# A change to a kernel

A Trainium2 kernel in Tile. Each change is traced through the code before it is run; then its result is given, and at the end why.

## The inputs

From the reference program:

~~~python
kernel_name = 'mk_gps_d2_gnn_r32_340c74'
~~~

The reference program's inputs, by name, type and shape:

~~~text
x: float32 [3125, 256]
src: int32 [50000]
dst: int32 [50000]
edge_attr_2: float32 [50000, 2]
edge_weight: float32 [50000]
L0_gnn_weight: float32 [256, 256]
L0_gnn_bias: float32 [256]
L0_mix_t: float32 [4]
L0_mix_w_qkv: float32 [256, 384]
L0_mix_mem_kv: float32 [2, 4, 32, 4]
L0_mix_w_out: float32 [128, 256]
L0_mix_b_out: float32 [256]
L0_mix_g_out: float32 [256]
L0_mix_g_pre: float32 [256]
L0_ffn_Wr: float32 [256, 8]
L0_ffn_W1s: float32 [256, 1024]
L0_ffn_b1s: float32 [1024]
L0_ffn_W2s: float32 [1024, 256]
L0_ffn_b2s: float32 [256]
L0_ffn_W1p: float32 [8, 256, 1024]
L0_ffn_b1p: float32 [8, 1024]
L0_ffn_W2p: float32 [8, 1024, 256]
L0_ffn_b2p: float32 [8, 256]
L1_gnn_W_forward: float32 [64, 256]
L1_gnn_W_reverse: float32 [64, 256]
L1_gnn_attn_forward: float32 [1, 4, 64]
L1_mix_Wqkv: float32 [1536, 256]
L1_mix_Wout: float32 [256, 512]
L1_mix_bout: float32 [256]
L1_ffn_W_gat: float32 [256, 16]
L1_ffn_att_src: float32 [4, 4]
L1_ffn_att_dst: float32 [4, 4]
L1_ffn_b_gat: float32 [16]
L1_ffn_ln_gamma: float32 [16]
L1_ffn_ln_beta: float32 [16]
L1_ffn_W1: float32 [4, 256, 512]
L1_ffn_b1: float32 [4, 512]
L1_ffn_W2: float32 [4, 512, 256]
L1_ffn_b2: float32 [4, 256]
L1_ffn_edge_index: int32 [2, 32768]
~~~

## The kernel

This version passes the check below. Parts that the changes do not touch are left out, as marked.

~~~python
from contextlib import ExitStack
import concourse.bass as bass
import concourse.tile as tile
from concourse import mybir
from concourse.masks import make_identity
from concourse._compat import with_exitstack
F32 = mybir.dt.float32
F32R = mybir.dt.float32r
I32 = mybir.dt.int32
AF = mybir.ActivationFunctionType
OP = mybir.AluOpType
AX = mybir.AxisListType
PSUM = bass.MemoryType.PSUM
DRAM = bass.MemoryType.DRAM
N = 3125
D = 256
P = 125
NT = 25
CHUNKS = ((0, 4), (4, 4), (8, 4), (12, 4), (16, 3), (19, 3), (22, 3))
E = 50000
GE = 1024
NG = 49
NJ = 8 * NG
LAST = E - (NG - 1) * GE
GROUP = 8
EJ = 256
TABLES = 3
# ... lines 28 to 35 left out
def scatter(nc, table, idx, rows, add=False):
    kw = {"compute_op": OP.add} if add else {}
    return nc.gpsimd.indirect_dma_start(
        out=table, out_offset=bass.IndirectOffsetOnAxis(ap=idx, axis=0),
        in_=rows, in_offset=None, **kw)
def row_bcast(ap, parts):
    return bass.AP(tensor=ap.tensor, offset=ap.offset, ap=[[0, parts], [1, ap.size()]])
def rows_of(table):
    return table.rearrange("(p t) d -> p t d", p=P)
class Kernel:
# ... lines 46 to 49 left out
    def pools(self, c, space=None, **bufs):
        kw = {} if space is None else {"space": space}
        return [c.enter_context(self.tc.tile_pool(name=n, bufs=b, reuse_waits="tile", **kw))
                for n, b in bufs.items()]
    def constants(self):
# ... lines 55 to 57 left out
        for t0, n in CHUNKS:
# ... lines 59 to 63 left out
        self.zrow = self.zeros[:, :D]
        nc.scalar.dma_start(self.xp[P:], self.zrow[P:, None, :].to_broadcast([128 - P, NT, D]))
        self.ident = c.tile([128, 128], F32, name="ident")
        make_identity(nc, self.ident)
        self.spare = c.tile([128, 1], F32, name="spare")
        nc.gpsimd.iota(self.spare, pattern=[[0, 1]], base=N, channel_multiplier=1,
                       allow_small_or_imprecise_dtypes=True)
# ... lines 71 to 101 left out
        self.limits = c.tile([128, 8], F32, name="limits")
# ... lines 103 to 107 left out
        nc.vector.tensor_scalar(self.limits, self.places, 2.0, None, op0=OP.mult)
# ... lines 109 to 113 left out
        self.ones = c.tile([128, 1], F32, name="ones")
# ... lines 115 to 117 left out
        self.cols = c.tile([128, total], F32, name="cols")
        self.col_at = {}
        with self.tc.tile_pool(name="c_s", bufs=1, side="right") as sp, \
                self.tc.tile_pool(name="c_p", bufs=1, space=PSUM) as pp:
            st = sp.tile([total, 128], F32, name="c_st")
# ... lines 123 to 132 left out
    def col(self, name, i):
        j = self.col_at[name] + i
        return self.cols[:, j:j + 1]
# ... lines 136 to 140 left out
    def layernorm(self, pool, psum, tag, xT, xn=None, done=None, newton=None):
        nc = self.nc
        st = pool.tile([P, NT, 6], F32, name="ln_st" + tag)
        mv = pool.tile([P, NT, 2], F32, name="ln_mv" + tag)
        rs = pool.tile([P, NT], F32, name="ln_rs" + tag)
        for c, (t0, n) in enumerate(CHUNKS):
# ... lines 147 to 151 left out
            for i0 in range(0, n, 2):
                m = min(2, n - i0)
                if xn is not None:
                    row = xn[:, t0 + i0:t0 + i0 + m, :]
                else:
                    row = pool.tile([P, 2, D], F32, name="ln_row" + tag, bufs=2)
# ... lines 158 to 161 left out
                pt = psum.tile([128, 2, 2, P], F32, name="ln_pt")
# ... lines 163 to 171 left out
    def inverse_root(self, out, v, scale=1.0, pool=None):
# ... lines 173 to 178 left out
        nc.vector.tensor_scalar(w, v, scale, LN_EPS, op0=OP.mult, op1=OP.add)
        g = pool.tile(list(out.shape), I32, name="nt_g", bufs=2)
        nc.vector.tensor_scalar(g, w.bitcast(I32), 1, None, op0=OP.logical_shift_right)
# ... lines 182 to 191 left out
    def token_matmul(self, out, xT, t, w):
        c, t0 = [(c, t0) for c, (t0, _) in enumerate(CHUNKS) if t0 <= t][-1]
        for k in range(2):
            self.nc.tensor.matmul(out, xT[c][:, k, (t - t0) * P:(t - t0 + 1) * P], w[:, k, :],
                                  start=(k == 0), stop=(k == 1))
    def edge_loads(self, c):
        self.ek = c.enter_context(self.tc.tile_pool(name="edges", bufs=1))
        self.dst = self.edge_column(self.ek, self.a["dst"], I32, "e_dst")
        self.first = self.ek.tile([1, NG], I32, name="e_first")
        v = self.a["dst"]
        self.nc.sync.dma_start(self.first, bass.AP(tensor=v.tensor, offset=v.offset,
                                                   ap=[[0, 1], [GE, NG], [1, 1]]))
    def edge_setup(self):
        nc, tc, a, ek = self.nc, self.tc, self.a, self.ek
        self.wgt = self.edge_column(ek, a["edge_weight"], F32, "e_w")
        self.src = self.edge_column(ek, a["src"], I32, "e_src")
# ... lines 208 to 212 left out
        nc.gpsimd.affine_select(out=self.is_edge, in_=self.is_edge, compare_op=OP.is_gt, fill=0.0, base=E,
                                pattern=[[-GE, NG], [-1, 8]], channel_multiplier=-8)
# ... lines 215 to 217 left out
        self.base_i = ek.tile([1, NG], I32, name="e_base")
        self.lost_i = ek.tile([1, 1], I32, name="e_lost")
        self.sel = ek.tile([128, NG], F32, name="e_sel")
        with tc.tile_pool(name="es", bufs=1, side="right") as w, tc.tile_pool(name="ep", bufs=1, space=PSUM) as pp:
            ff = w.tile([1, NG], F32, name="es_ff")
            nc.vector.tensor_copy(ff, self.first)
            row = w.tile([1, NG + 1], F32, name="es_row")
            nc.vector.memset(row, float(N))
            nc.vector.tensor_tensor_scan(row[:, :NG], ff, ff, 0.0, OP.max, OP.max)
            nc.vector.tensor_copy(self.base_i, row[:, :NG])
            pb = pp.tile([128, NG + 1], F32, name="ep_b")
            nc.tensor.matmul(pb, self.all1[:1, :], row, start=True, stop=True)
            base = w.tile([128, NG + 1], F32, name="es_base")
            nc.vector.tensor_copy(base, pb)
            nc.vector.tensor_sub(self.sel, base[:, 1:], base[:, :NG])
            nc.vector.tensor_scalar(self.sel, self.sel, self.part, None, op0=OP.is_equal)
            df = w.tile([128, NG, 8], F32, name="es_df")
            nc.vector.tensor_copy(df.rearrange("p g i -> p (g i)"), self.dst)
            ok = w.tile([128, NG, 8], F32, name="es_ok")
            rel = self.rel.rearrange("p (g i) -> p g i", i=8)
            shape = [128, NG, 8]
            nc.vector.tensor_tensor(ok, df, base[:, 1:, None].to_broadcast(shape), OP.is_le)
            nc.vector.tensor_sub(df, df, base[:, :NG, None].to_broadcast(shape))
# ... lines 241 to 243 left out
            nc.vector.tensor_scalar(rel, rel, 1.0, None, op0=OP.subtract)
            left = w.tile([128, NJ], F32, name="es_left")
            self.left_of(left, slice(0, NJ))
            n = w.tile([128, 1], F32, name="es_n")
            nc.vector.tensor_reduce(n, left, AX.X, OP.add)
            pn = pp.tile([128, 1], F32, name="ep_n")
            nc.tensor.matmul(pn, self.all1, n, start=True, stop=True)
            nc.vector.tensor_copy(self.lost_i, pn[:1, :])
    def base_of(self, g):
        if g == 0:
            self.users = {}
        with ExitStack() as c:
            if g > 3:
                c.enter_context(self.tc.issue_after(self.users[g - 4]))
            return self.nc.sync.value_load(self.base_i[0:1, g:g + 1], min_val=0, max_val=N - 1)
    def based(self, g, instruction):
        self.users[g] = instruction.ins
    def left_of(self, out, cols):
        nc = self.nc
        nc.vector.tensor_scalar(out, self.rel[:, cols], 0.0, None, op0=OP.is_lt)
        nc.vector.tensor_mul(out, out, self.is_edge[:, cols])
    def edge_column(self, pool, ap, dtype, name, width=1):
        nc = self.nc
        t = pool.tile([128, NG, 8 * width], dtype, name=name)
        nc.gpsimd.memset(t[:, NG - 1, :], 0)
        m = 8 * width
        nc.sync.dma_start(t[:, :NG - 1, :], bass.AP(tensor=ap.tensor, offset=ap.offset,
                                                    ap=[[m, 128], [GE * width, NG - 1], [1, m]]))
        nc.sync.dma_start(t[:LAST // 8, NG - 1, :],
                          bass.AP(tensor=ap.tensor, offset=ap.offset + (NG - 1) * GE * width,
                                  ap=[[m, LAST // 8], [1, m]]))
# ... lines 275 to 305 stand in the diff
        shape = [128, 4, 128]
        self.nc.vector.tensor_tensor(oh, self.lane[:, None, :].to_broadcast(shape),
                                     self.rel[:, j0:j0 + 4, None].to_broadcast(shape), OP.is_equal)
        return oh
    def layer0_mix(self):
# ... lines 311 to 317 stand in the diff
            nc.sync.dma_start(wqkv, a["L0_mix_w_qkv"].rearrange("(k p) m -> p k m", p=128))
            wout = big.tile([128, D], F32, name="wout")
            nc.sync.dma_start(wout, a["L0_mix_w_out"])
            mem = big.tile([128, 2, 4], F32, name="mem")
            for i in range(2):
                nc.sync.dma_start(mem[:, i, :], a["L0_mix_mem_kv"][i].rearrange("h d m -> (h d) m"))
            b_gnn = self.bcast(big, "L0_gnn_bias")
# ... lines 325 to 351 stand in the diff
                b = self.base_of(g)
# ... lines 353 to 367 stand in the diff
                        pm = ps_m.tile([128, 2, D], F32, name="pmsg")
                        v = ed.tile([128, 2, D], F32, name="summed", bufs=4)
                        for q in range(2):
                            nc.tensor.matmul(pm[:, q, :], cw_[:, i + q, :], win, start=True, stop=True)
# ... lines 372 to 386 stand in the diff
                        nc.vector.tensor_scalar(msg[:, 0, :], msg[:, 0, :], wo[:, 8 * g + i:8 * g + i + 1], None,
                                                op0=OP.mult)
                        pm = ps_m.tile([128, D], F32, name="pmsg")
                        nc.tensor.matmul(pm, S[i // 4][:, i % 4, :], msg[:, 0, :], start=True, stop=True)
                        nc.scalar.copy(msg[:, 1, :], pm)
# ... lines 392 to 475 stand in the diff
            with tc.If(n_lost > 0):
                other_edges()
            for t0 in range(0, NT, 2):
                n = min(2, NT - t0)
                s = slice(t0, t0 + n)
                for k, tab in enumerate(tabs):
                    r = ed.tile([P, 2, D], F32, name=("summed", "S", "oh")[k], bufs=4)
                    nc.sync.dma_start(r[:, :n, :], rows_of(tab[:N])[:, s, :])
                    nc.vector.tensor_add(self.x[:, s, :], self.x[:, s, :], r[:, :n, :])
    def before_layer1(self, pool, psum):
        nc, a = self.nc, self.a
        W, HD = 68, 64
        self.att = self.edge_column(self.pre, a["edge_attr_2"], F32, "e_att", 2)
        wtab = self.wtab = self.dram.tile([N + 128, W1], F32, name="wtab")
        with self.tc.issue_after(self.begun.ins):
            nc.sync.dma_start(rows_of(wtab[:N]), self.zeros[:P, None, :].to_broadcast([P, NT, W1]))
            nc.sync.dma_start(wtab[N:], self.zeros)
        wcat = self.wcat = self.pre.tile([128, 2, 2 * W], F32, name="wcat")
        attn = pool.tile([4, HD], F32, name="attn")
        nc.sync.dma_start(attn, a["L1_gnn_attn_forward"][0])
        attnT = pool.tile([HD, 4], F32, name="attnT")
        pt = psum.tile([HD, 4], F32, name="pt")
        nc.tensor.transpose(pt, attn, self.ident[:4, :4])
        nc.vector.tensor_copy(attnT, pt)
        for i, name in enumerate(("L1_gnn_W_forward", "L1_gnn_W_reverse")):
            w = pool.tile([HD, D], F32, name="w_nat")
            nc.sync.dma_start(w, a[name])
            for k in range(2):
                wk_ = w[:, k * 128:(k + 1) * 128]
                pt = psum.tile([128, HD], F32, name="pt")
                nc.tensor.transpose(pt, wk_, self.ident[:HD, :HD])
                nc.vector.tensor_copy(wcat[:, k, i * W:i * W + HD], pt)
                pt = psum.tile([128, 4], F32, name="pt")
                nc.tensor.matmul(pt, wk_, attnT, start=True, stop=True)
                nc.vector.tensor_copy(wcat[:, k, i * W + HD:(i + 1) * W], pt)
    def inverse_norm(self, pool, work, x, tag):
        nc = self.nc
        r = pool.tile([P, NT], F32, name="rn" + tag)
        for t in range(NT):
            sq = work.tile([P, D], F32, name="sq", bufs=2)
            nc.scalar.activation(sq, x[:, t, :], AF.Square, accum_out=r[:, t:t + 1])
        nc.scalar.activation(r, r, AF.Sqrt)
        self.invert_norm(r)
        return r
    def invert_norm(self, r):
        nc = self.nc
        nc.vector.tensor_scalar(r, r, 1e-12, None, op0=OP.max)
        nc.vector.reciprocal(r, r)
        nc.vector.tensor_scalar(r, r, float(D) ** 0.5, None, op0=OP.mult)
    def top_two(self, pool, v, ne, tag, parts=128):
# ... lines 526 to 528 left out
        nc.gpsimd.affine_select(out=tie, in_=tie, compare_op=OP.is_gt, fill=0.0, base=0,
# ... lines 530 to 532 left out
        for t0 in range(0, NT, 5):
            s = slice(t0, t0 + 5)
# ... lines 535 to 539 left out
            nc.vector.tensor_tensor(gt, other, own, OP.is_gt)
            nc.vector.tensor_tensor(eq, other, own, OP.is_equal)
# ... lines 542 to 574 left out
    def layer0_ffn(self):
        nc, tc, a = self.nc, self.tc, self.a
        NE, FC, TS, TILES = 8, 8, 256, 32
        SC = 2 * TILES
        with ExitStack() as c:
            big = c.enter_context(tc.tile_pool(name="f0", bufs=1))
            wp = c.enter_context(tc.tile_pool(name="f0w", bufs=2))
            xp = c.enter_context(tc.tile_pool(name="f0x", bufs=2))
            hp = c.enter_context(tc.tile_pool(name="f0h", bufs=2))
            ps_t = c.enter_context(tc.tile_pool(name="f0pt", bufs=2, space=PSUM))
            ps_h = c.enter_context(tc.tile_pool(name="f0ph", bufs=3, space=PSUM))
            ps_y = c.enter_context(tc.tile_pool(name="f0py", bufs=2, space=PSUM))
            ps_r = c.enter_context(tc.tile_pool(name="f0pr", bufs=1, space=PSUM))
# ... lines 588 to 617 left out
            st = big.tile([128, NT, 6], F32, name="f_st")
# ... lines 619 to 622 left out
                pt = ps_t.tile([128, 2, 2, 128], F32, name="pt")
# ... lines 624 to 632 left out
            for t0 in range(0, NT, 2):
# ... lines 634 to 640 left out
                row = xp.tile([128, 2, D], F32, name="row", bufs=3)
                for i in range(n):
                    nc.scalar.activation(row[:, i, :], self.xp[:, t0 + i, :], AF.Identity,
                                         bias=nb[:, t0 + i:t0 + i + 1], scale=rs[:, t0 + i:t0 + i + 1])
# ... lines 645 to 665 left out
            src, dst = mask, cum
            step = 1
            while step < NT:
                nc.vector.tensor_copy(dst[:, :step, :], src[:, :step, :])
                nc.vector.tensor_add(dst[:, step:, :], src[:, step:, :], src[:, :NT - step, :])
                src, dst = dst, (cu2 if dst is cum else cum)
                step *= 2
            cum = src
            pc = ps_r.tile([128, 2, NE], F32, name="pr")
            nc.tensor.matmul(pc[:, 0, :], self.above, cum[:, NT - 1, :], start=True, stop=True)
            nc.tensor.matmul(pc[:, 1, :], self.all1, cum[:, NT - 1, :], start=True, stop=True)
            cnt = big.tile([128, 2, NE], F32, name="cnt")
# ... lines 678 to 723 left out
            col = big.tile([128, 2, NT], I32, name="slot_c")
# ... lines 725 to 751 left out
                pt = ps_t.tile([NE + 1, 4, 128], F32, name="pt")
                for i in range(n):
                    nc.tensor.transpose(pt[:, i, :], gate[:, t0 + i, :], self.ident)
                gT = xp.tile([NE + 1, 4, 128], F32, name="row", bufs=3)
# ... lines 756 to 758 left out
                    py = ps_y.tile([128, 2, D], F32, name="py")
# ... lines 760 to 765 left out
            def hidden(x, w, n, bias):
# ... lines 767 to 770 left out
                for f0 in range(0, FC, 2):
                    ph = ps_h.tile([128, 2, TS], F32, name="ph")
                    g = hp.tile([128, 2, TS], F32, name="g", bufs=3)
                    for i in range(2):
                        cols = slice((f0 + i) * 128, (f0 + i + 1) * 128)
# ... lines 776 to 788 left out
            def shared(w, t0, n):
                row = xp.tile([128, 2, D], F32, name="row", bufs=3)
# ... lines 791 to 795 left out
                    py = ps_y.tile([128, 2, D], F32, name="py")
# ... lines 797 to 802 left out
            def expert(j):
                e = nc.sync.value_load(exp_i[0:1, j:j + 1], min_val=0, max_val=NE - 1)
                w = weights(e1[bass.ds(e * D, D), :], e2[bass.ds(e * FC * 128, FC * 128), :])
                row = xp.tile([128, 2, D], F32, name="row", bufs=3)
# ... lines 807 to 810 left out
                def rest():
                    py = ps_y.tile([128, 2, D], F32, name="py")
                    y = xp.tile([128, 2, D], F32, name="y")
                    for i in range(2):
                        output(py[:, i, :], h, w[2:], i)
                        nc.scalar.activation(y[:, i, :], py[:, i, :], AF.Copy,
                                             scale=g_slot[:, 2 * j + i:2 * j + i + 1])
# ... lines 818 to 841 left out
    def layer1_mix(self):
        nc, tc, a = self.nc, self.tc, self.a
        W, HD, R = 68, 64, 65
        V = 4 * R
        with ExitStack() as c:
            big, wk, ed = self.pools(c, l1=1, l1w=2, l1e=2)
            att, wcat, wtab, zero = self.att, self.wcat, self.wtab, self.zeros
            tab1 = self.dram.tile([N, 2 * W], F32, name="tab1")
            with ExitStack() as m:
                ps_a, ps_k, ps_c, ps_s, ps_m = self.pools(m, PSUM, l1pa=2, l1pk=2, l1pc=1, l1ps=1, l1pm=2)
                xT = self.chunk_tiles(big, "xT2")
                def table(t0, n):
                    st = self.pre.tile([P, 2, 2 * W], F32, name="t1_st", bufs=4)
                    pm = ps_k.tile([P, 2, 2 * W], F32, name="pk")
# ... lines 856 to 860 left out
                def messages(g):
# ... lines 862 to 865 left out
                    for i in range(8):
                        for k in range(2):
                            part = got[:, i, k * W:(k + 1) * W]
                            nc.scalar.activation(part, part, AF.Copy, scale=att[:, 8 * g + i, k:k + 1])
# ... lines 870 to 873 left out
                def values(pool, msg, ex):
                    v = pool.tile([128, 8, 4, R], F32, name="v1", bufs=2)
                    nc.scalar.copy(v[:, :, :, 0], ex)
# ... lines 877 to 882 left out
                for g in range(NG):
                    msg = messages(g)
                    s = msg[:, :, HD:]
                    if g == NG - 1:
                        nc.vector.tensor_add(s, s, self.penalty[:, :, None].to_broadcast([128, 8, 4]))
                    gm = ed.tile([128, 4], F32, name="gm")
                    nc.vector.tensor_reduce(gm, s.rearrange("p i h -> p h i"), AX.X, OP.max)
                    pt = ps_s.tile([4, 128], F32, name="psm")
                    nc.tensor.transpose(pt, gm, self.ident)
                    last, top = top, ed.tile([4, 1], F32, name="top")
                    nc.vector.tensor_reduce(top, pt, AX.X, OP.max)
# ... lines 894 to 896 left out
                    nc.tensor.transpose(pt, top.to_broadcast([4, 128]), self.ident[:4, :4])
                    last, mx = mx, ed.tile([128, 4], F32, name="mx")
                    nc.vector.tensor_copy(mx, pt)
                    ex = ed.tile([128, 9, 4], F32, name="ex")
                    nc.vector.tensor_sub(ex[:, :8, :], s, mx[:, None, :].to_broadcast([128, 8, 4]))
                    nc.vector.tensor_sub(ex[:, 8, :], mx if last is None else last, mx)
                    nc.scalar.activation(ex, ex, AF.Exp)
                    v = values(ed, msg, ex[:, :8, :])
                    oh = [self.in_window(ed, 8 * g + i) for i in (0, 4)]
                    acc = ps_m.tile([128, 4, R], F32, name="acc")
                    if g:
                        old = ed.tile([128, 4, R], F32, name="old")
                        nc.vector.tensor_mul(old, o[:, :V].rearrange("p (h r) -> p h r", h=4),
                                             ex[:, 8, :, None].to_broadcast([128, 4, R]))
                    for i in range(8):
                        if g and i == 7:
                            nc.tensor.matmul(acc[:1], self.sel[:, g - 1:g], old, start=False, stop=False)
                        nc.tensor.matmul(acc, oh[i // 4][:, i % 4, :], v[:, i, :, :], start=(i == 0), stop=(i == 7))
                    o = ed.tile([128, V + 4], F32, name="o1", bufs=3)
                    nc.scalar.copy(o[:, :V], acc.rearrange("p h r -> p (h r)"))
                    nc.vector.tensor_copy(o[:, V:], mx)
                    b = self.base_of(g)
                    self.based(g, nc.sync.dma_start(wtab[bass.ds(b, 128), :], o))
                self.galerkin(big, wk, ps_a, ps_k, ps_c, xT)
            def other_edges():
                with tc.tile_pool(name="l1o", bufs=1) as op, \
                        tc.tile_pool(name="l1op", bufs=1, space=PSUM) as pp:
                    lost = self.dram.tile([N + 128, V], F32, name="lost")
                    nc.sync.dma_start(rows_of(lost[:N]), zero[:P, None, :V].to_broadcast([P, NT, V]))
                    nc.sync.dma_start(lost[N:], zero[:, :V])
                    dst_f = op.tile([128, NJ], F32, name="e_dstf")
                    nc.vector.tensor_copy(dst_f, self.dst)
                    for g in range(NG):
                        msg = messages(g)
                        cols = slice(8 * g, 8 * g + 8)
                        lo = op.tile([128, 8], F32, name="lo1")
                        self.left_of(lo, cols)
                        ex = op.tile([128, 8, 4], F32, name="ex1")
                        nc.vector.tensor_sub(ex, msg[:, :, HD:], mx[:, None, :].to_broadcast([128, 8, 4]))
                        nc.vector.tensor_scalar(ex, ex, 0.0, None, op0=OP.min)
# ... lines 937 to 943 stand in the diff
                            vo = op.tile([128, V], F32, name="vo", bufs=2)
                            nc.scalar.copy(vo, pm.rearrange("p h r -> p (h r)"))
                            scatter(nc, lost[:], target[:, i:i + 1], vo, add=True)
                    for t in range(NT):
                        r = op.tile([P, V + 4], F32, name="r_w")
                        nc.sync.dma_start(r, rows_of(wtab[:N])[:, t, :])
                        q = op.tile([P, V], F32, name="r_l")
                        nc.sync.dma_start(q, rows_of(lost[:N])[:, t, :])
                        f = op.tile([P, 4], F32, name="r_f")
                        self.relative(f, r[:, V:], mx[:P])
                        rv = r[:, :V].rearrange("p (h r) -> p h r", h=4)
                        nc.vector.tensor_mul(rv, rv, f[:, :, None].to_broadcast([P, 4, R]))
                        nc.vector.tensor_add(r[:, :V], r[:, :V], q)
                        nc.vector.tensor_copy(r[:, V:], mx[:P])
                        nc.sync.dma_start(rows_of(wtab[:N])[:, t, :], r)
            n_lost = nc.values_load(self.lost_i[0:1, 0:1], min_val=0, max_val=E)
            with tc.If(n_lost > 0):
                other_edges()
            for t0, n in CHUNKS:
                s = slice(t0, t0 + n)
                r = ed.tile([P, 4, V + 4], F32, name="r1", bufs=3)
                nc.sync.dma_start(r[:, :n, :], rows_of(wtab[:N])[:, s, :])
                rv = r[:, :n, :V].rearrange("p t (h r) -> p t h r", h=4)
                f = ed.tile([P, 4, 4], F32, name="f1")
                self.relative(f[:, :n, :], r[:, :n, V:], mx[:P, None, :].to_broadcast([P, n, 4]))
                den = ed.tile([P, 4, 4], F32, name="den1")
                nc.vector.tensor_mul(den[:, :n, :], rv[:, :, :, 0], f[:, :n, :])
                nc.vector.tensor_scalar(den[:, :n, :], den[:, :n, :], 1e-10, None, op0=OP.add)
                nc.vector.reciprocal(den[:, :n, :], den[:, :n, :])
                nc.vector.tensor_mul(den[:, :n, :], den[:, :n, :], f[:, :n, :])
                nc.vector.tensor_mul(rv[:, :, :, 1:], rv[:, :, :, 1:],
                                     den[:, :n, :, None].to_broadcast([P, n, 4, HD]))
# ... lines 976 to 978 left out
    def relative(self, f, own, top):
# ... lines 980 to 982 left out
        nc.scalar.activation(f, f, AF.Exp)
    def galerkin(self, big, wk, ps_a, ps_k, ps_c, xT):
# ... lines 985 to 987 left out
        for s in (slice(0, 64), slice(64, 128)):
            nc.gpsimd.memset(less_mean[s, s], -1.0 / 64)
        nc.vector.tensor_add(less_mean, less_mean, self.ident)
        wkv = big.tile([128, 2, 1024], F32, name="wkv")
        for c4 in range(2):
# ... lines 993 to 995 left out
            for k in range(2):
                pt = ps_a.tile([128, 4, 128], F32, name="ln_pt")
# ... lines 998 to 1000 left out
                nc.scalar.copy(wkv[:, k, 512 * c4:512 * c4 + 512],
                               pt.rearrange("p a b -> p (a b)"))
        pc = ps_c.tile([128, 4, 128], F32, name="pdots")
        B = 3
        for t0 in range(0, NT, B):
# ... lines 1006 to 1019 left out
            both = wk.tile([P, B, 8], F32, name="kv_both")
            nc.vector.tensor_mul(both[:, :n, :], var[:, :, 0:8], var[:, :, 8:16])
            for t in range(n):
                nc.vector.tensor_mul(kv[:, t, 8:, :], kv[:, t, 8:, :],
                                     both[:, t, :, None].to_broadcast([P, 8, 64]))
                for hp in range(4):
                    nc.tensor.matmul(pc[:, hp, :],
# ... lines 1027 to 1029 left out
                                     skip_group_check=True)
# ... lines 1031 to 1038 left out
            pt = ps_a.tile([128, 4, 128], F32, name="ln_pt")
# ... lines 1040 to 1043 left out
        for hp in range(4):
            pm = ps_a.tile([128, D], F32, name="ln_pt")
# ... lines 1046 to 1050 left out
        for k in range(2):
            pm = ps_a.tile([128, D], F32, name="ln_pt")
# ... lines 1053 to 1058 left out
        for t in range(NT):
            pm = ps_k.tile([P, D], F32, name="pk")
# ... lines 1061 to 1097 left out
            pt = psum.tile([128, EJ], F32, name="ln_pt")
# ... lines 1099 to 1135 left out
        ends = psum.tile([20, 2, 128], F32, name="ln_pt")
# ... lines 1137 to 1153 left out
    def edge_bounds(self, keep, pool, psum, pair):
# ... lines 1155 to 1158 left out
        row = pool.tile([128, NT + 1], F32, name="row_f")
        hd = pair()[:, 0, :128]
        heads = psum.tile([128, 128], F32, name="pt")
# ... lines 1162 to 1167 left out
        nc.vector.tensor_scalar(row, row, 1.0, 0.0, op0=OP.subtract, op1=OP.max)
        ri = pool.tile([128, NT + 1], I32, name="row_i")
        nc.vector.tensor_copy(ri, row)
        begin = pool.tile([128, NT + 1], F32, name="begin")
# ... lines 1172 to 1178 left out
        nc.vector.scalar_tensor_tensor(begin, row, float(EJ), begin, op0=OP.mult, op1=OP.add)
        start, after = begin[:, :NT], begin[:, 1:]
# ... lines 1181 to 1186 left out
        nc.vector.tensor_scalar(stop, after, 1.0, 0.0, op0=OP.subtract, op1=OP.max)
        self.g_end = keep.tile([128, NT], I32, name="g_end")
        nc.vector.tensor_copy(self.g_end, stop)
        row = pool.tile([128, NT], I32, name="rowi")
        nc.vector.tensor_scalar(row, self.g_end, 8, None, op0=OP.logical_shift_right)
# ... lines 1192 to 1204 left out
    def layer1_ffn(self):
        nc, tc, a = self.nc, self.tc, self.a
        NE, FC, C = 4, 4, 24
        with ExitStack() as c:
            big = c.enter_context(tc.tile_pool(name="f1", bufs=1))
            ga = c.enter_context(tc.tile_pool(name="f1g", bufs=2))
            ps_t = c.enter_context(tc.tile_pool(name="f1pt", bufs=2, space=PSUM))
            ps_h = c.enter_context(tc.tile_pool(name="f1ph", bufs=2, space=PSUM))
            ps_y = c.enter_context(tc.tile_pool(name="f1py", bufs=2, space=PSUM))
            ps_e = c.enter_context(tc.tile_pool(name="f1pe", bufs=1, space=PSUM))
# ... lines 1215 to 1223 left out
            st = big.tile([128, NT, 6], F32, name="f1_st")
# ... lines 1225 to 1228 left out
            def transposed(t0, n):
                row = ga.tile([128, 2, D], F32, name="row")
# ... lines 1231 to 1233 left out
                pt = ps_t.tile([128, 2, 2, 128], F32, name="pt")
# ... lines 1235 to 1258 left out
            first = ga.tile([128, C], F32, name="first", bufs=1)
# ... lines 1260 to 1309 left out
            wk = work.enter_context(tc.tile_pool(name="f1w", bufs=2))
# ... lines 1311 to 1332 left out
            def hidden(e, xh, xl, n):
# ... lines 1334 to 1337 left out
                for f0 in range(0, FC, 2):
                    ph = ps_h.tile([128, 2, 256], F32, name="ph")
                    g = wk.tile([128, 2, 256], F32, name="gel", bufs=2)
                    for i in range(2):
                        def cols(w, k):
# ... lines 1343 to 1345 left out
                        nc.scalar.activation(g[:, i, :m], ph[:, i, :m], AF.Gelu,
                                             bias=self.col("L1_ffn_b1", e * FC + f0 + i))
# ... lines 1348 to 1351 left out
                py = ps_y.tile([128, 2, D], F32, name="py")
# ... lines 1353 to 1398 left out
                pt = ps_t.tile([128, 4, 128], F32, name="pt")
# ... lines 1400 to 1406 left out
    def layer1_gates(self, c, big, ga, ps_t, ps_e, vec, node, states, diff, last):
        nc, tc = self.nc, self.tc
        NE = 4
        sp = c.enter_context(tc.tile_pool(name="f1s", bufs=1))
        d = sp.tile([P, NE - 1, NT, D], F32, name="d")
        for t0, n in CHUNKS:
# ... lines 1413 to 1419 left out
        pt = ps_t.tile([20, 2, 128], F32, name="pt")
# ... lines 1421 to 1443 left out
        pb = ps_t.tile([128, 2, 20], F32, name="pt")
# ... lines 1445 to 1452 left out
        for t0 in range(0, NT, 5):
            pc = ps_e.tile([128, 5, 40], F32, name="pe")
# ... lines 1455 to 1482 left out
        den, agg = tot[:, :, 0:4], tot[:, :, 4:]
# ... lines 1484 to 1508 left out
        for t0, n in CHUNKS:
# ... lines 1510 to 1515 left out
def kernel_body(ctx: ExitStack, tc: tile.TileContext, a, out):
# ... lines 1517 to 1523 left out
    k.pre = edges.enter_context(tc.tile_pool(name="pre", bufs=1, side="right", reuse_waits="tile"))
# ... lines 1525 to 1555 left out
~~~

## The check

Each version is built for the chip and then run in the instruction-level simulator with its race detector on. The run must end, and the outputs must be finite and agree with the reference within bounds. A version can fail by a data race, a semaphore race, a deadlock, NaN or inf, wrong values, a read of memory that it has not written, or a refusal by the build. The simulator fills memory that was never written with NaN and refuses most reads of bytes that still belong to an earlier tile. Tile gives a tile its slot at its first write; tiles of one tag take their slots in the order in which the code first writes them, while other ready work may be reordered; a deadlock over slots is found when the kernel is built.

## Change 1, to the kernel above

~~~diff
--- before.py
+++ after.py
@@ -275,31 +275,34 @@
         if width > 1:
             return t.rearrange("p g (i w) -> p (g i) w", w=width)
         return t.rearrange("p g i -> p (g i)")
-    def same_target(self, pool, psum, ps_name, psum_n, idx_f, j0, n, room=GROUP, bufs=4):
+    def same_target(self, pool, psum, idx, idx_f, row, g, bufs=4):
         nc = self.nc
+        n = GROUP
+        cols = slice(n * g, n * g + n)
         S = []
-        pn = psum_n.tile([128, room, 8], F32, name="pnum")
+        pn = psum.tile([128, n, 8], F32, name="pnum")
+        every = pool.tile([128, GE], I32, name="every", bufs=bufs // 2)
+        m = GE if g < NG - 1 else LAST
+        if m < GE:
+            nc.vector.memset(every[:, m:], 0)
+        nc.sync.dma_start(every[:, :m], bass.AP(tensor=row.tensor, offset=row.offset + g * GE,
+                                                ap=[[0, 128], [1, m]]))
+        every = every.rearrange("p (e i) -> p i e", i=n)
         for i0 in range(0, n, 4):
-            m = min(4, n - i0)
             S.append(pool.tile([128, 4, 128], F32, name="S", bufs=bufs))
-            pt = psum.tile([128, 4, 128], F32, name=ps_name)
-            for i in range(m):
-                j = j0 + i0 + i
-                nc.tensor.transpose(pt[:, i, :], idx_f[:, j:j + 1].to_broadcast([128, 128]), self.ident)
-            nc.vector.tensor_tensor(S[-1][:, :m, :], pt[:, :m, :],
-                                    idx_f[:, j0 + i0:j0 + i0 + m, None].to_broadcast([128, m, 128]), OP.is_equal)
-            for i in range(m):
+            self.same = nc.vector.tensor_tensor(
+                S[-1], every[:, i0:i0 + 4, :],
+                idx[:, n * g + i0:n * g + i0 + 4, None].to_broadcast([128, 4, 128]), OP.is_equal)
+            for i in range(4):
                 nc.tensor.matmul(pn[:, i0 + i, :], S[-1][:, i, :], self.places, start=True, stop=True)
-        more = pool.tile([128, room, 8], F32, name="more", bufs=2)
-        nc.vector.tensor_tensor(more[:, :n, :], pn[:, :n, :],
-                                self.limits[:, None, :].to_broadcast([128, n, 8]), OP.is_gt)
-        cnt = pool.tile([128, room], F32, name="cnt", bufs=2)
-        nc.vector.tensor_reduce(cnt[:, :n], more[:, :n, :], AX.X, OP.max)
-        off = pool.tile([128, room], F32, name="off", bufs=2)
-        nc.vector.scalar_tensor_tensor(off[:, :n], idx_f[:, j0:j0 + n], self.spare, cnt[:, :n],
-                                       op0=OP.subtract, op1=OP.mult)
-        target = pool.tile([128, room], I32, name="target", bufs=3)
-        nc.vector.tensor_sub(target[:, :n], idx_f[:, j0:j0 + n], off[:, :n])
+        more = pool.tile([128, n, 8], F32, name="more", bufs=2)
+        nc.vector.tensor_tensor(more, pn, self.limits[:, None, :].to_broadcast([128, n, 8]), OP.is_gt)
+        cnt = pool.tile([128, n], F32, name="cnt", bufs=2)
+        nc.vector.tensor_reduce(cnt, more, AX.X, OP.max)
+        off = pool.tile([128, n], F32, name="off", bufs=2)
+        nc.vector.scalar_tensor_tensor(off, idx_f[:, cols], self.spare, cnt, op0=OP.subtract, op1=OP.mult)
+        target = pool.tile([128, n], I32, name="target", bufs=3)
+        nc.vector.tensor_sub(target, idx_f[:, cols], off)
         return S, target
     def in_window(self, pool, j0):
         oh = pool.tile([128, 4, 128], F32, name="oh", bufs=4)
@@ -311,7 +314,7 @@
         nc, tc, a = self.nc, self.tc, self.a
         with ExitStack() as c:
             big, ed = self.pools(c, l0=1, l0e=1)
-            ps_t, ps_n, ps_m, ps_a, ps_f, ps_c = self.pools(c, PSUM, l0pt=1, l0pn=1, l0pm=2, l0pa=2, l0pf=1, l0pc=1)
+            ps_n, ps_m, ps_a, ps_f, ps_c = self.pools(c, PSUM, l0pn=1, l0pm=2, l0pa=2, l0pf=2, l0pc=1)
             wg = self.wg
             wgt = self.wgt
             wqkv = big.tile([128, 2, 384], F32, name="wqkv")
@@ -325,27 +328,25 @@
             b_out = self.bcast(big, "L0_mix_b_out")
             g_out = self.bcast(big, "L0_mix_g_out")
             tabs = [self.dram.tile([N + 128, D], F32, name=f"acc0_{k}") for k in range(TABLES)]
-            def begin(k):
+            def begin(k, t0, n):
                 what = self.zrow[:P] if k < TABLES - 1 else b_gnn
-                nc.sync.dma_start(rows_of(tabs[k][:N]), what[:, None, :].to_broadcast([P, NT, D]))
-                nc.sync.dma_start(tabs[k][N:], self.zrow)
-            begin(0)
+                nc.sync.dma_start(rows_of(tabs[k][:N])[:, t0:t0 + n, :],
+                                  what[:, None, :].to_broadcast([P, n, D]))
+            begin(0, 0, NT)
             xn = big.tile([P, NT, D], F32, name="xn")
             xT = self.chunk_tiles(big, "xT0")
             sup = self.dram.tile([N + 128, D], F32, name="support")
             nc.sync.dma_start(sup[N:], self.zrow)
             def support(t0, n):
-                st = ed.tile([P, 2, D], F32, name="sup_st", bufs=4)
+                st = ed.tile([P, 2, D], F32, name="summed", bufs=4)
                 pm = ps_m.tile([P, 2, D], F32, name="pmsg")
                 for i in range(n):
                     self.token_matmul(pm[:, i, :], xT, t0 + i, wg)
                 nc.scalar.copy(st[:, :n, :], pm[:, :n, :])
-                self.stored = nc.sync.dma_start(rows_of(sup[:N])[:, t0:t0 + n, :], st[:, :n, :])
+                stored = nc.sync.dma_start(rows_of(sup[:N])[:, t0:t0 + n, :], st[:, :n, :])
+                with tc.issue_after(stored.ins):
+                    begin(1, t0, n)
             mv, rs = self.layernorm(big, ps_a, "0", xT, xn, support)
-            rn = self.inverse_norm(big, ed, xn, "a")
-            with tc.issue_after(self.stored.ins):
-                for k in range(1, TABLES):
-                    begin(k)
             src_f = ed.tile([128, NJ], F32, name="e_srcf")
             nc.vector.tensor_copy(src_f, self.src)
             def edges(g):
@@ -353,15 +354,16 @@
                 win = ed.tile([128, D], F32, name="win", bufs=3)
                 begun = nc.sync.dma_start(win, sup[bass.ds(b, 128), :])
                 self.based(g, begun)
-                S, target = self.same_target(ed, ps_t, "ptgt", ps_n, src_f, 8 * g, 8)
+                S, target = self.same_target(ed, ps_n, self.src, src_f, a["src"], g)
                 for i0 in range(0, 8, 4):
                     oh = self.in_window(ed, 8 * g + i0)
                     for i in range(4):
                         j = 8 * g + i0 + i
-                        nc.scalar.activation(oh[:, i, :], oh[:, i, :], AF.Copy, scale=wgt[:, j:j + 1])
+                        wait = [nc.scalar.activation(oh[:, i, :], oh[:, i, :], AF.Copy, scale=wgt[:, j:j + 1])]
                     pc = ps_f.tile([128, 4, 128], F32, name="pcoef")
                     for i in range(4):
-                        nc.tensor.matmul(pc[:, i, :], oh[:, i, :], S[i0 // 4][:, i, :], start=True, stop=True)
+                        coef = nc.tensor.matmul(pc[:, i, :], oh[:, i, :], S[i0 // 4][:, i, :],
+                                                start=True, stop=True)
                     cw_ = ed.tile([128, 4, 128], F32, name="coef", bufs=2)
                     nc.scalar.copy(cw_, pc)
                     for i in range(0, 4, 2):
@@ -372,15 +374,15 @@
                         nc.scalar.copy(v, pm)
                         for q in range(2):
                             j = i0 + i + q
-                            scatter(nc, tabs[(8 * g + j) % TABLES][:], target[:, j:j + 1], v[:, q, :], add=True)
-                return begun
+                            scatter(nc, tabs[(8 * g + j) % (TABLES - (g == 0))][:], target[:, j:j + 1], v[:, q, :], add=True)
+                return [begun, self.same, *wait, coef]
             def other_edges():
                 for g in range(NG):
                     s = slice(8 * g, 8 * g + 8)
                     wo = ed.tile([128, NJ], F32, name="wo")
                     self.left_of(wo[:, s], s)
                     nc.vector.tensor_mul(wo[:, s], wo[:, s], wgt[:, s])
-                    S, target = self.same_target(ed, ps_t, "ptgt", ps_n, src_f, 8 * g, 8)
+                    S, target = self.same_target(ed, ps_n, self.src, src_f, a["src"], g)
                     for i in range(8):
                         msg = ed.tile([128, 2, D], F32, name="summed", bufs=4)
                         gather(nc, msg[:, 0, :], sup[:], self.dst[:, 8 * g + i:8 * g + i + 1])
@@ -392,84 +394,97 @@
                         scatter(nc, tabs[0][:], target[:, i:i + 1], msg[:, 1, :], add=True)
             for g in range(NG):
                 begun = edges(g)
+                if g == 0:
+                    with tc.issue_after(begun[0].ins):
+                        begin(TABLES - 1, 0, NT)
+                        for tab in tabs:
+                            nc.sync.dma_start(tab[N:], self.zrow)
                 if g == 2:
-                    self.begun = begun
-            nc.vector.tensor_add(self.x, self.x, xn)
-            for k in range(2):
-                nc.vector.tensor_scalar(wqkv[:, k, :], wqkv[:, k, :], self.col("L0_mix_g_pre", k), None,
-                                        op0=OP.mult)
-            qkv = big.tile([P, NT, 384], F32, name="qkv")
-            for t in range(NT):
-                pm = ps_a.tile([P, 384], F32, name="ln_pt")
-                self.token_matmul(pm, xT, t, wqkv)
-                nc.scalar.activation(qkv[:, t, :], pm, AF.Copy, scale=rn[:, t:t + 1])
-            q, k_, v_ = qkv[:, :, 0:128], qkv[:, :, 128:256], qkv[:, :, 256:384]
-            kmx = big.tile([P, 128], F32, name="kmx")
-            nc.vector.tensor_reduce(kmx, k_.rearrange("p t d -> p d t"), AX.X, OP.max)
-            pt = ps_a.tile([128, P], F32, name="ln_pt")
-            nc.tensor.transpose(pt, kmx, self.ident[:P, :P])
-            kcol = big.tile([128, 2], F32, name="kcol")
-            nc.vector.tensor_reduce(kcol[:, 0:1], pt, AX.X, OP.max)
-            nc.vector.tensor_reduce(kcol[:, 1:2], mem[:, 0, :], AX.X, OP.max)
-            kmax = big.tile([128, 2], F32, name="kmax")
-            nc.vector.tensor_tensor(kmax[:, 0:1], kcol[:, 0:1], kcol[:, 1:2], OP.max)
-            nc.vector.tensor_scalar(kmax[:, 1:2], kmax[:, 0:1], -1.0, None, op0=OP.mult)
-            pt = ps_a.tile([P, 128], F32, name="ln_pt")
-            nc.tensor.transpose(pt, kmax[:, 0:1].to_broadcast([128, P]), self.ident)
-            kb = big.tile([P, 128], F32, name="kb")
-            nc.vector.tensor_copy(kb, pt)
-            nc.vector.tensor_sub(k_, k_, kb[:, None, :].to_broadcast([P, NT, 128]))
-            nc.scalar.activation(k_, k_, AF.Exp)
-            kv_mem = big.tile([128, 2, 4], F32, name="kv_mem")
-            nc.scalar.activation(kv_mem[:, 0, :], mem[:, 0, :], AF.Exp, bias=kmax[:, 1:2])
-            nc.vector.tensor_copy(kv_mem[:, 1, :], mem[:, 1, :])
-            memT = big.tile([4, 2, 128], F32, name="memT")
-            for i in range(2):
-                pt = ps_a.tile([4, 128], F32, name="ln_pt")
-                nc.tensor.transpose(pt, kv_mem[:, i, :], self.ident)
-                nc.vector.tensor_copy(memT[:, i, :], pt)
-            qh = q.rearrange("p t (h d) -> p t h d", h=4)
-            qs = big.tile([P, NT, 4], F32, name="qs")
-            nc.vector.tensor_reduce(qs, qh, AX.X, OP.max)
-            nc.vector.tensor_sub(qh, qh, qs[:, :, :, None].to_broadcast([P, NT, 4, 32]))
-            nc.scalar.activation(q, q, AF.Exp)
-            qz = big.tile([P, NT, 4], F32, name="qz")
-            nc.vector.tensor_reduce(qz, qh, AX.X, OP.add)
-            nc.vector.reciprocal(qz, qz)
-            nc.vector.tensor_mul(qh, qh, qz[:, :, :, None].to_broadcast([P, NT, 4, 32]))
-            both = ps_c.tile([128, 132], F32, name="pctx")
-            pc, pd = both[:, :128], both[:, 128:129]
-            for t in range(NT + 1):
-                k1, v1, n1 = ((k_[:, t, :], v_[:, t, :], P) if t < NT else (memT[:, 0, :], memT[:, 1, :], 4))
-                nc.tensor.matmul(pc, v1, k1, start=(t == 0), stop=(t == NT), skip_group_check=True)
-                nc.tensor.matmul(pd, k1, self.ones[:n1], start=False, stop=(t == NT), skip_group_check=True)
-            ctxT = big.tile([128, 128], F32, name="ctxT")
-            nc.vector.memset(ctxT, 0.0)
-            for h in range(4):
-                s = slice(32 * h, 32 * h + 32)
-                nc.vector.tensor_copy(ctxT[s, s], pc[s, s])
-            den = big.tile([128, 1], F32, name="den")
-            nc.vector.reciprocal(den, pd)
-            pm = ps_a.tile([128, D], F32, name="ln_pt")
-            nc.tensor.matmul(pm, ctxT, wout, start=True, stop=True)
-            cw = big.tile([128, D], F32, name="cw")
-            nc.vector.tensor_scalar(cw, pm, den, 32.0 ** -0.5, op0=OP.mult, op1=OP.mult)
-            ymix = big.tile([P, NT, D], F32, name="xn")
-            for t0, n in CHUNKS:
-                pt = ps_a.tile([128, 4, P], F32, name="ln_pt")
-                for i in range(n):
-                    nc.tensor.transpose(pt[:, i, :], q[:, t0 + i, :], self.ident[:P, :P])
-                qT = ed.tile([128, 4, P], F32, name="qT", bufs=2)
-                nc.scalar.copy(qT[:, :n, :], pt[:, :n, :])
-                for i in range(n):
-                    pm = ps_a.tile([P, D], F32, name="ln_pt")
-                    nc.tensor.matmul(pm, qT[:, i, :], cw, start=True, stop=True)
-                    nc.vector.tensor_add(ymix[:, t0 + i, :], pm, b_out)
-            rn2 = self.inverse_norm(big, ed, ymix, "b")
-            for t in range(NT):
-                nc.vector.scalar_tensor_tensor(ymix[:, t, :], ymix[:, t, :], rn2[:, t:t + 1], g_out,
-                                               op0=OP.mult, op1=OP.mult)
-            nc.vector.tensor_add(self.x, self.x, ymix)
+                    first = begun
+                    self.begun = begun[0]
+            with ExitStack() as behind:
+                for b in first:
+                    behind.enter_context(tc.issue_after(b.ins))
+                rn = self.inverse_norm(big, ed, xn, "a")
+                for t0, n in CHUNKS:
+                    nc.vector.tensor_add(self.x[:, t0:t0 + n, :], self.x[:, t0:t0 + n, :], xn[:, t0:t0 + n, :])
+                for k in range(2):
+                    nc.vector.tensor_scalar(wqkv[:, k, :], wqkv[:, k, :], self.col("L0_mix_g_pre", k), None,
+                                            op0=OP.mult)
+                qkv = big.tile([P, NT, 384], F32, name="qkv")
+                for t in range(NT):
+                    pm = ps_a.tile([P, 384], F32, name="ln_pt")
+                    self.token_matmul(pm, xT, t, wqkv)
+                    nc.scalar.activation(qkv[:, t, :], pm, AF.Copy, scale=rn[:, t:t + 1])
+                q, k_, v_ = qkv[:, :, 0:128], qkv[:, :, 128:256], qkv[:, :, 256:384]
+                kmx = big.tile([P, 128], F32, name="kmx")
+                nc.vector.tensor_reduce(kmx, k_.rearrange("p t d -> p d t"), AX.X, OP.max)
+                pt = ps_a.tile([128, P], F32, name="ln_pt")
+                nc.tensor.transpose(pt, kmx, self.ident[:P, :P])
+                kcol = big.tile([128, 2], F32, name="kcol")
+                nc.vector.tensor_reduce(kcol[:, 0:1], pt, AX.X, OP.max)
+                nc.vector.tensor_reduce(kcol[:, 1:2], mem[:, 0, :], AX.X, OP.max)
+                kmax = big.tile([128, 2], F32, name="kmax")
+                nc.vector.tensor_tensor(kmax[:, 0:1], kcol[:, 0:1], kcol[:, 1:2], OP.max)
+                nc.vector.tensor_scalar(kmax[:, 1:2], kmax[:, 0:1], -1.0, None, op0=OP.mult)
+                pt = ps_a.tile([P, 128], F32, name="ln_pt")
+                nc.tensor.transpose(pt, kmax[:, 0:1].to_broadcast([128, P]), self.ident)
+                kb = big.tile([P, 128], F32, name="kb")
+                nc.vector.tensor_copy(kb, pt)
+                nc.vector.tensor_sub(k_, k_, kb[:, None, :].to_broadcast([P, NT, 128]))
+                nc.scalar.activation(k_, k_, AF.Exp)
+                kv_mem = big.tile([128, 2, 4], F32, name="kv_mem")
+                nc.scalar.activation(kv_mem[:, 0, :], mem[:, 0, :], AF.Exp, bias=kmax[:, 1:2])
+                nc.vector.tensor_copy(kv_mem[:, 1, :], mem[:, 1, :])
+                memT = big.tile([4, 2, 128], F32, name="memT")
+                for i in range(2):
+                    pt = ps_a.tile([4, 128], F32, name="ln_pt")
+                    nc.tensor.transpose(pt, kv_mem[:, i, :], self.ident)
+                    nc.vector.tensor_copy(memT[:, i, :], pt)
+                qh = q.rearrange("p t (h d) -> p t h d", h=4)
+                qs = big.tile([P, NT, 4], F32, name="qs")
+                nc.vector.tensor_reduce(qs, qh, AX.X, OP.max)
+                nc.vector.tensor_sub(qh, qh, qs[:, :, :, None].to_broadcast([P, NT, 4, 32]))
+                nc.scalar.activation(q, q, AF.Exp)
+                qz = big.tile([P, NT, 4], F32, name="qz")
+                nc.vector.tensor_reduce(qz, qh, AX.X, OP.add)
+                nc.vector.reciprocal(qz, qz)
+                nc.vector.tensor_mul(qh, qh, qz[:, :, :, None].to_broadcast([P, NT, 4, 32]))
+                both = ps_c.tile([128, 132], F32, name="pctx")
+                pc, pd = both[:, :128], both[:, 128:129]
+                for t in range(NT + 1):
+                    k1, v1, n1 = ((k_[:, t, :], v_[:, t, :], P) if t < NT else (memT[:, 0, :], memT[:, 1, :], 4))
+                    nc.tensor.matmul(pc, v1, k1, start=(t == 0), stop=(t == NT), skip_group_check=True)
+                    nc.tensor.matmul(pd, k1, self.ones[:n1], start=False, stop=(t == NT), skip_group_check=True)
+                ctxT = big.tile([128, 128], F32, name="ctxT")
+                nc.vector.memset(ctxT, 0.0)
+                for h in range(4):
+                    s = slice(32 * h, 32 * h + 32)
+                    nc.vector.tensor_copy(ctxT[s, s], pc[s, s])
+                den = big.tile([128, 1], F32, name="den")
+                nc.vector.reciprocal(den, pd)
+                pm = ps_a.tile([128, D], F32, name="ln_pt")
+                nc.tensor.matmul(pm, ctxT, wout, start=True, stop=True)
+                cw = big.tile([128, D], F32, name="cw")
+                nc.vector.tensor_scalar(cw, pm, den, 32.0 ** -0.5, op0=OP.mult, op1=OP.mult)
+                ymix = big.tile([P, NT, D], F32, name="xn")
+                for t0, n in CHUNKS:
+                    pt = ps_a.tile([128, 4, P], F32, name="ln_pt")
+                    for i in range(n):
+                        nc.tensor.transpose(pt[:, i, :], q[:, t0 + i, :], self.ident[:P, :P])
+                    qT = ed.tile([128, 4, P], F32, name="qT", bufs=2)
+                    nc.scalar.copy(qT[:, :n, :], pt[:, :n, :])
+                    for i in range(n):
+                        pm = ps_a.tile([P, D], F32, name="ln_pt")
+                        nc.tensor.matmul(pm, qT[:, i, :], cw, start=True, stop=True)
+                        nc.vector.tensor_add(ymix[:, t0 + i, :], pm, b_out)
+                rn2 = self.inverse_norm(big, ed, ymix, "b")
+                for t0, n in CHUNKS:
+                    for t in range(t0, t0 + n):
+                        nc.vector.scalar_tensor_tensor(ymix[:, t, :], ymix[:, t, :], rn2[:, t:t + 1], g_out,
+                                                       op0=OP.mult, op1=OP.mult)
+                    s = slice(t0, t0 + n)
+                    nc.vector.tensor_add(self.x[:, s, :], self.x[:, s, :], ymix[:, s, :])
             with tc.tile_pool(name="l0so", bufs=1) as so:
                 self.sort_edges(self.sorted, so, ps_a)
             n_lost = nc.values_load(self.lost_i[0:1, 0:1], min_val=0, max_val=E)
@@ -937,7 +952,7 @@
                         nc.scalar.activation(ex, ex, AF.Exp)
                         nc.vector.tensor_mul(ex, ex, lo[:, :, None].to_broadcast([128, 8, 4]))
                         v = values(ed, msg, ex)
-                        S, target = self.same_target(op, pp, "po", pp, dst_f, 8 * g, 8, bufs=2)
+                        S, target = self.same_target(op, pp, self.dst, dst_f, a["dst"], g, bufs=2)
                         for i in range(8):
                             pm = pp.tile([128, 4, R], F32, name="pmo")
                             nc.tensor.matmul(pm, S[i // 4][:, i % 4, :], v[:, i, :, :], start=True, stop=True)
~~~

### Trace

1. The diff in order.
- `same_target`: drops the PSUM transposes and tag `ptgt`/`po`. Adds tag `every` [128, 1024] I32, `bufs // 2` slots, filled by a broadcast DMA from `row`. S is now compared from two SBUF I32 operands. `room` is gone.
- Layer 0 PSUM pools: `l0pt` removed, `l0pf` goes from 1 to 2.
- `begin(k, t0, n)`: writes rows below N only. The tail write `tabs[k][N:]` leaves it.
- `support`: tag `sup_st` becomes `summed`, and each store is followed by `begin(1, t0, n)`.
- `edges`: new call form, modulus `TABLES - (g == 0)`, returns four instructions.
- Loop: at g == 0 after `edges(0)`, table 2 begins and all three tails are zeroed.
- Dense block: traced under `issue_after` of group 2's instructions, with `rn` moved in and the adds chunked.
- Layer 1 `other_edges`: new call form with `dst`.

2. Does `every` line up with the edge columns? `edge_column` puts edge 1024g + 8p + i at partition p, column 8g+i. `every` holds edge 1024g + c at free position c, and `"p (e i) -> p i e"` with i=8 gives position 8e+i, hence e=128. For g=0, i=3, e=5, position 43 is edge 43, which sits at partition 5, column 3. S[p, i, e] compares lane p with lane e, as the transpose did. A middle trip g=24 starts at 24576, and column 192+i matches. For g=48, m = 50000 - 49152 = 848, the memset covers 848..1023 (176 values) with 0, and the DMA fills 0..847. `edge_column` fills 848/8 = 106 partitions and leaves 0 in the other 22. Positions 848 and up are e >= 106, also 0. The two agree.

3. Are the new operands legal? VectorE reads I32 at unit or stepped positions and computes in fp32, and node numbers below 2^24 are exact. Both inputs are in SBUF from partition 0, so the different-quadrant hazard does not arise. The source step of 0 is a repeated source, which the Trainium skill's DMA page permits. S is [128, 4, 128] on both sides. The rearranged view keeps partitions in dim 0.

4. Space and banks. `ed` loses `sup_st`: 4 x 2048 = 8192 bytes. It gains `every`: 2 x 4096 = 8192 bytes. The net is zero. PSUM banks are 1+2+2+2+1 = 8, each tile at most 2048 bytes (`pcoef` 4 x 128 x 4 = 2048). Layer 1's lost-edge pool gains one slot of 4096 bytes since bufs=2 gives 1, and drops the `po` bank. Its total rests on left-out pools, and growth is small.

5. Could tag `summed` deadlock between `support` and `edges`? `support` writes about 13 or more tiles before `edges(0)`, each released by its sync store. `edges` tiles are released by gpsimd scatters. `begin(1, ...)` follows its store on the same engine and needs no slot. No cycle appears.

6. Does the dense block under `issue_after` make a cycle? The targets come from g=2: `begun` (sync), `self.same` (VectorE), an ACT instruction and `coef` (TensorE). Group 2 needs `sup`, S, `oh` and the ed pools, none produced by the dense block. Tag `ln_pt` is not written by `edges`. `ymix` reuses tag `xn`, whose last readers are the chunked `self.x` adds traced before it. `rn` is created before its first use in `scale=rn[:, t:t+1]`. The chunks cover 4+4+4+4+3+3+3 = 25 tokens. Edges point only from later to earlier trace, and this closes.

7. Who writes the body rows of each table before its first scatter? Table 0: `begin(0, 0, NT)`, all 25 tokens. Table 1: `begin(1, t0, n)` for each support piece, the same pieces that fill `sup`. Table 2: after `edges(0)`. In group 0, (0 + j) % 2 takes values 0, 1, 0, 1 and never 2. From group 1, (8 + j) % 3 reaches table 2, after its begin in the trace. Tile orders these by their overlapping accesses, so the bodies close.

8. Who writes rows N..N+127 before group 0's scatters? The scatter target is the whole table `tabs[...][:]`, [3253, 256]. `target = idx - (idx - spare) * cnt`. With `cnt` = 1 this is `spare` = N + p, since `spare` comes from iota with base 3125 and multiplier 1. With `cnt` = 0 it is the node. So a lane beaten by a duplicate in its column adds into row 3125 + p.

9. Is `cnt` ever 1 in group 0? A column holds 128 source numbers out of 3125. Were they spread evenly, 128 x 127 / 2 / 3125 gives about 2.6 equal pairs a column, about 21 over eight columns. The lines that draw `src` are not printed, so this is an estimate, but an input with no repeat in all eight columns would be unusual.

10. Which earlier write covers those rows? The old `begin` issued `nc.sync.dma_start(tabs[k][N:], self.zrow)` before `edges(0)`. The new `begin` stops at `tabs[k][:N]`. The only remaining tail write, `nc.sync.dma_start(tab[N:], self.zrow)`, stands under `if g == 0` after `begun = edges(g)`. Its bytes overlap group 0's scatters, so Tile orders it behind them. `self.zrow` into `sup[N:]` is another tensor.

11. Is the access a read? `scatter(..., add=True)` passes `compute_op` add. The Trainium skill's DMA page says an accumulating DMA reads its destination and writes it later. For j = 0 and j = 1, table 0 and table 1 rows N+p hold nothing written by this kernel, so the sum starts from NaN fill. The later zero write clears those rows, and the final loads take only `rows_of(tab[:N])`, so the NaN would not reach `self.x`. The fault is the unwritten read itself, not the output value.

12. Remaining places. Moving group 0 off table 2 does not change the sum of the three tables. Layer 1's call takes `self.dst`, `dst_f` and `a["dst"]`, all of one column order. The doubled `pcoef` has its own banks. The tail writes of tables 0 and 1 at g=0 wait until group 0's scatters finish, but those scatters' loads come earlier in the trace, so they end.

13. Weighing. Steps 2 to 7 and 12 give no fault. Steps 8 to 11 give an accumulate onto unwritten tail rows in group 0, on every schedule, once a duplicate source occurs. What stays open is whether the check counts an accumulate's destination as a read, since the garbage is overwritten and never used. The forecast is a failure by a read of never-written DRAM, with NaN on the way as its other face.

Verdict before the run: it reads memory that it has not written, or goes out of bounds (chance of passing: 36 in 100).

### Result

The version passed the check.

## Why change 1 passed

A near version was refused by the build:

~~~text
ValueError: Not enough space for pool "l0so" with 10.15625 kb per partition, max_allocated=0 in MemoryType.SB. There was 7.53125 kb per partition left
  Pool allocated at kernel.py:488
  line 1568, in kernel: kernel_body(tc, args, out)
~~~

From that version to this one:

~~~diff
--- before.py
+++ after.py
@@ -282,5 +282,5 @@
         S = []
         pn = psum.tile([128, n, 8], F32, name="pnum")
-        every = pool.tile([128, GE], I32, name="every", bufs=2)
+        every = pool.tile([128, GE], I32, name="every", bufs=bufs // 2)
         m = GE if g < NG - 1 else LAST
         if m < GE:
@@ -339,5 +339,5 @@
             nc.sync.dma_start(sup[N:], self.zrow)
             def support(t0, n):
-                st = ed.tile([P, 2, D], F32, name="sup_st", bufs=4)
+                st = ed.tile([P, 2, D], F32, name="summed", bufs=4)
                 pm = ps_m.tile([P, 2, D], F32, name="pmsg")
                 for i in range(n):
~~~

The place where the near version's build stopped is SBUF space in layer 0. The change adds `every = pool.tile([128, GE], I32, name="every", bufs=bufs // 2)`. With the default `bufs=4` that is 2 x 4096 = 8192 bytes per partition in `ed`.

The line that pays for it is `st = ed.tile([P, 2, D], F32, name="summed", bufs=4)`. The near version kept the tag `sup_st`, a separate 4 x 2048 = 8192 bytes. The build then had 7.53125 KiB left for `l0so`, which needs 10.15625: short by 2.625. Sharing the tag `summed`, whose tiles have the same size and count, returns 8 KiB, so 15.53125 KiB is left and 5.375 spare. The other differing line leaves layer 0 at two slots. It cuts the call with `bufs=2` in layer 1 to one. The need and the remainder come from the message, the sizes from the code.

Sharing is safe because each `support` tile is freed by its store to `sup`, which waits on no later scatter.

The tail rows reach no output either. `nc.sync.dma_start(tab[N:], self.zrow)` overlaps group 0's whole-table scatters, so Tile puts it after them, and the final loads take only `rows_of(tab[:N])`. Whatever group 0 adds there reaches no output.

On a chip. No chip run of this version is shown, and a pass in the simulator leaves that open.

The trace in hindsight. Step 11 went wrong: "The fault is the unwritten read itself, not the output value." It assumed that the destination of an accumulating scatter into a DRAM tile fails the check as a read of unwritten memory. Step 13 left that open and still forecast a failure by a read of unwritten memory. The pass does not show which holds: such a read is tolerated, or no lane of group 0 was sent to its spare row. Step 9's estimate of about 21 equal pairs makes the first likely. What the code did show is that those rows are scratch: zeroed after group 0 and never loaded, as step 11 itself found.

Step 4 found the right net of zero but named neither `l0so` nor the tag merge as what decides it. Step 5's "about 13 or more" `support` tiles is likely 14 if `support` is called once per pair: two for each of seven chunks. The other numbers recount correctly.

To carry over. When a change adds a per-group buffer to a full pool, check which tag gives back the same bytes and whether its tiles are freed before the new sharer needs them. For float32 scratch rows in DRAM that only accumulate, trace whether any load reads them before ranking their unwritten start as a failure.
